# Reworking the hold helper: a small engine instruction in place of an already-met semaphore wait, in both the feed-forward and retention stages

A Trainium2 kernel in raw Bass, reviewed for correctness before it was run.

## The reference

~~~python
import numpy as np
import jax
import jax.numpy as jnp
def _softmax(x, axis=-1):
    return jax.nn.softmax(x, axis=axis)
def _gelu(x):
    return jax.nn.gelu(x, approximate=True)
def _silu(x):
    return jax.nn.silu(x)
def _sigmoid(x):
    return jax.nn.sigmoid(x)
def _layernorm(x, axis=-1, eps=1e-05):
    m = jnp.mean(x, axis=axis, keepdims=True)
    v = jnp.var(x, axis=axis, keepdims=True)
    return (x - m) / jnp.sqrt(v + eps)
def _scatter_add(tgt, idx, src, axis=0):
    return tgt.at[idx].add(src)
def _segment_sum(src, seg, n):
    return jax.ops.segment_sum(src, seg, n)
kernel_name = 'mk_macaron_d1_jaxref_r8_806b67'
def setup_inputs(seed: int=0):
    np.random.seed(seed)
    _w = jnp.asarray
    def _L0_attn_setup():
        import jax, jax.numpy as jnp
        import numpy as np
        L, H, D_MODEL, FFN = (2, 8, 128, 512)
        HD = D_MODEL // H
        SCALE_BASE = 64
        EPS = 1e-05
        def _layernorm(x, w, b):
            mu = x.mean(-1, keepdims=True)
            var = ((x - mu) ** 2).mean(-1, keepdims=True)
            return (x - mu) * jax.lax.rsqrt(var + EPS) * w + b
        def _groupnorm(y, w, b):
            B, S, _ = y.shape
            yg = y.reshape(B, S, H, HD)
            mu = yg.mean(-1, keepdims=True)
            var = ((yg - mu) ** 2).mean(-1, keepdims=True)
            yn = ((yg - mu) * jax.lax.rsqrt(var + EPS)).reshape(B, S, H * HD)
            return yn * w + b
        def _xpos_tables(S):
            scale_vec = (np.arange(0, HD, 2) + 0.4 * HD) / (1.4 * HD)
            power = (np.arange(S, dtype=np.float64) / SCALE_BASE)[:, None]
            scale = scale_vec[None, :] ** power
            half = HD // 2
            inv_freq = 1.0 / 10000.0 ** (np.arange(half, dtype=np.float64) / half)
            ang = np.arange(S, dtype=np.float64)[:, None] * inv_freq[None, :]
            sin, cos = (np.sin(ang), np.cos(ang))
            dup = lambda m: jnp.asarray(np.repeat(m, 2, axis=-1).astype(np.float32))
            return (dup(sin * scale), dup(cos * scale), dup(sin / scale), dup(cos / scale))
        def _rotate_every_two(x):
            x1, x2 = (x[..., ::2], x[..., 1::2])
            return jnp.stack((-x2, x1), axis=-1).reshape(x.shape)
        def _decay_mask(S):
            gammas = 1.0 - np.exp(np.linspace(np.log(1.0 / 32), np.log(1.0 / 64), H))
            n = np.arange(S)[:, None]
            m = np.arange(S)[None, :]
            diff = (n - m).astype(np.float64)
            D = np.where(n >= m, gammas[:, None, None] ** diff[None], 0.0)
            return jnp.asarray(D.astype(np.float32))
        key = jax.random.key(seed)
        ks = jax.random.split(key, 8)
        B, S = (2, 256)
        rn = lambda k, shape, s: jax.random.normal(k, shape, dtype=jnp.float32) * s
        return {'X': rn(ks[0], (B, S, D_MODEL), 1.0), 'ln1_w': jnp.ones((L, D_MODEL), jnp.float32), 'ln1_b': jnp.zeros((L, D_MODEL), jnp.float32), 'ln2_w': jnp.ones((L, D_MODEL), jnp.float32), 'ln2_b': jnp.zeros((L, D_MODEL), jnp.float32), 'WQ': rn(ks[1], (L, H, D_MODEL, HD), 1.0 / D_MODEL), 'WK': rn(ks[2], (L, H, D_MODEL, HD), 1.0 / D_MODEL), 'WV': rn(ks[3], (L, H, D_MODEL, HD), 1.0 / D_MODEL), 'gn_w': jnp.ones((L, D_MODEL), jnp.float32), 'gn_b': jnp.zeros((L, D_MODEL), jnp.float32), 'WG': rn(ks[4], (L, D_MODEL, D_MODEL), 1.0 / D_MODEL), 'WO': rn(ks[5], (L, D_MODEL, D_MODEL), 1.0 / D_MODEL), 'ffn_w1': rn(ks[6], (L, D_MODEL, FFN), 1.0 / np.sqrt(D_MODEL)), 'ffn_b1': jnp.zeros((L, FFN), jnp.float32), 'ffn_w2': rn(ks[7], (L, FFN, D_MODEL), 1.0 / np.sqrt(FFN)), 'ffn_b2': jnp.zeros((L, D_MODEL), jnp.float32)}
    _L0_attn_in = _L0_attn_setup()
    def _L0_ffn_setup():
        import jax, jax.numpy as jnp
        import numpy as np
        NUM_EXPERTS = 8
        TOP_K = 2
        NUM_GRIDS = 8
        INV_DENOM = 0.5
        GRID = np.linspace(-1.2, 0.2, NUM_GRIDS).astype(np.float32)
        LN_EPS = 1e-05
        def _layernorm(x, g, b):
            mu = x.mean(-1, keepdims=True)
            var = x.var(-1, keepdims=True)
            return (x - mu) * jax.lax.rsqrt(var + LN_EPS) * g + b
        def _rswaf(x, grid):
            t = jnp.tanh((x[..., None] - grid) * INV_DENOM)
            return 1.0 - t * t
        key = jax.random.key(seed)
        ks = jax.random.split(key, 8)
        B, S, H, F = (1, 256, 128, 512)
        F2 = F // 2
        E2 = NUM_EXPERTS // 2
        G = NUM_GRIDS
        s = 0.02
        return {'hidden_states': jax.random.normal(ks[0], (B, S, H), jnp.float32), 'gate_W': jax.random.normal(ks[1], (H, NUM_EXPERTS), jnp.float32) * s, 'mlp_W1': jax.random.normal(ks[2], (E2, H, F), jnp.float32) * s, 'mlp_b1': jnp.zeros((E2, F), jnp.float32), 'mlp_W2': jax.random.normal(ks[3], (E2, F, H), jnp.float32) * s, 'mlp_b2': jnp.zeros((E2, H), jnp.float32), 'kan_ln_g0': jnp.ones((E2, H), jnp.float32), 'kan_ln_b0': jnp.zeros((E2, H), jnp.float32), 'kan_sl_W0': jax.random.normal(ks[4], (E2, H * G, F2), jnp.float32) * s, 'kan_sl_b0': jnp.zeros((E2, F2), jnp.float32), 'kan_ln_g1': jnp.ones((E2, F2), jnp.float32), 'kan_ln_b1': jnp.zeros((E2, F2), jnp.float32), 'kan_sl_W1': jax.random.normal(ks[5], (E2, F2 * G, H), jnp.float32) * s, 'kan_sl_b1': jnp.zeros((E2, H), jnp.float32)}
    _L0_ffn_in = _L0_ffn_setup()
    _d = {'L0_attn_X': _L0_attn_in['X'], 'L0_attn_ln1_w': _L0_attn_in['ln1_w'], 'L0_attn_ln1_b': _L0_attn_in['ln1_b'], 'L0_attn_ln2_w': _L0_attn_in['ln2_w'], 'L0_attn_ln2_b': _L0_attn_in['ln2_b'], 'L0_attn_WQ': _L0_attn_in['WQ'], 'L0_attn_WK': _L0_attn_in['WK'], 'L0_attn_WV': _L0_attn_in['WV'], 'L0_attn_gn_w': _L0_attn_in['gn_w'], 'L0_attn_gn_b': _L0_attn_in['gn_b'], 'L0_attn_WG': _L0_attn_in['WG'], 'L0_attn_WO': _L0_attn_in['WO'], 'L0_attn_ffn_w1': _L0_attn_in['ffn_w1'], 'L0_attn_ffn_b1': _L0_attn_in['ffn_b1'], 'L0_attn_ffn_w2': _L0_attn_in['ffn_w2'], 'L0_attn_ffn_b2': _L0_attn_in['ffn_b2'], 'L0_ffn_gate_W': _L0_ffn_in['gate_W'], 'L0_ffn_mlp_W1': _L0_ffn_in['mlp_W1'], 'L0_ffn_mlp_b1': _L0_ffn_in['mlp_b1'], 'L0_ffn_mlp_W2': _L0_ffn_in['mlp_W2'], 'L0_ffn_mlp_b2': _L0_ffn_in['mlp_b2'], 'L0_ffn_kan_ln_g0': _L0_ffn_in['kan_ln_g0'], 'L0_ffn_kan_ln_b0': _L0_ffn_in['kan_ln_b0'], 'L0_ffn_kan_sl_W0': _L0_ffn_in['kan_sl_W0'], 'L0_ffn_kan_sl_b0': _L0_ffn_in['kan_sl_b0'], 'L0_ffn_kan_ln_g1': _L0_ffn_in['kan_ln_g1'], 'L0_ffn_kan_ln_b1': _L0_ffn_in['kan_ln_b1'], 'L0_ffn_kan_sl_W1': _L0_ffn_in['kan_sl_W1'], 'L0_ffn_kan_sl_b1': _L0_ffn_in['kan_sl_b1']}
    _x0 = _d['L0_attn_X']
    _d['L0_attn_X'] = jax.random.normal(jax.random.fold_in(jax.random.key(seed), 1), (8, 512, 128), dtype=_x0.dtype)
    del _x0
    return _d
def reference(L0_attn_X, L0_attn_ln1_w, L0_attn_ln1_b, L0_attn_ln2_w, L0_attn_ln2_b, L0_attn_WQ, L0_attn_WK, L0_attn_WV, L0_attn_gn_w, L0_attn_gn_b, L0_attn_WG, L0_attn_WO, L0_attn_ffn_w1, L0_attn_ffn_b1, L0_attn_ffn_w2, L0_attn_ffn_b2, L0_ffn_gate_W, L0_ffn_mlp_W1, L0_ffn_mlp_b1, L0_ffn_mlp_W2, L0_ffn_mlp_b2, L0_ffn_kan_ln_g0, L0_ffn_kan_ln_b0, L0_ffn_kan_sl_W0, L0_ffn_kan_sl_b0, L0_ffn_kan_ln_g1, L0_ffn_kan_ln_b1, L0_ffn_kan_sl_W1, L0_ffn_kan_sl_b1):
    def _L0_attn_ref(X, ln1_w, ln1_b, ln2_w, ln2_b, WQ, WK, WV, gn_w, gn_b, WG, WO, ffn_w1, ffn_b1, ffn_w2, ffn_b2):
        import jax, jax.numpy as jnp
        import numpy as np
        L, H, D_MODEL, FFN = (2, 8, 128, 512)
        HD = D_MODEL // H
        SCALE_BASE = 64
        EPS = 1e-05
        def _layernorm(x, w, b):
            mu = x.mean(-1, keepdims=True)
            var = ((x - mu) ** 2).mean(-1, keepdims=True)
            return (x - mu) * jax.lax.rsqrt(var + EPS) * w + b
        def _groupnorm(y, w, b):
            B, S, _ = y.shape
            yg = y.reshape(B, S, H, HD)
            mu = yg.mean(-1, keepdims=True)
            var = ((yg - mu) ** 2).mean(-1, keepdims=True)
            yn = ((yg - mu) * jax.lax.rsqrt(var + EPS)).reshape(B, S, H * HD)
            return yn * w + b
        def _xpos_tables(S):
            scale_vec = (np.arange(0, HD, 2) + 0.4 * HD) / (1.4 * HD)
            power = (np.arange(S, dtype=np.float64) / SCALE_BASE)[:, None]
            scale = scale_vec[None, :] ** power
            half = HD // 2
            inv_freq = 1.0 / 10000.0 ** (np.arange(half, dtype=np.float64) / half)
            ang = np.arange(S, dtype=np.float64)[:, None] * inv_freq[None, :]
            sin, cos = (np.sin(ang), np.cos(ang))
            dup = lambda m: jnp.asarray(np.repeat(m, 2, axis=-1).astype(np.float32))
            return (dup(sin * scale), dup(cos * scale), dup(sin / scale), dup(cos / scale))
        def _rotate_every_two(x):
            x1, x2 = (x[..., ::2], x[..., 1::2])
            return jnp.stack((-x2, x1), axis=-1).reshape(x.shape)
        def _decay_mask(S):
            gammas = 1.0 - np.exp(np.linspace(np.log(1.0 / 32), np.log(1.0 / 64), H))
            n = np.arange(S)[:, None]
            m = np.arange(S)[None, :]
            diff = (n - m).astype(np.float64)
            D = np.where(n >= m, gammas[:, None, None] ** diff[None], 0.0)
            return jnp.asarray(D.astype(np.float32))
        B, S, _ = X.shape
        sinq, cosq, sink, cosk = _xpos_tables(S)
        Dm = _decay_mask(S)
        for i in range(L):
            Xn = _layernorm(X, ln1_w[i], ln1_b[i])
            Q = jnp.einsum('bsd,hdk->bhsk', Xn, WQ[i])
            K = jnp.einsum('bsd,hdk->bhsk', Xn, WK[i])
            V = jnp.einsum('bsd,hdk->bhsk', Xn, WV[i])
            Q = Q * cosq + _rotate_every_two(Q) * sinq
            K = K * cosk + _rotate_every_two(K) * sink
            scores = jnp.einsum('bhsk,bhtk->bhst', Q, K) * Dm[None]
            Yh = jnp.einsum('bhst,bhtk->bhsk', scores, V)
            Y = Yh.transpose(0, 2, 1, 3).reshape(B, S, H * HD)
            Y = _groupnorm(Y, gn_w[i], gn_b[i])
            G = jax.nn.silu(Xn @ WG[i])
            Y = G * Y @ WO[i] + X
            Yn = _layernorm(Y, ln2_w[i], ln2_b[i])
            X = jax.nn.silu(Yn @ ffn_w1[i] + ffn_b1[i]) @ ffn_w2[i] + ffn_b2[i] + Y
        return X
    def _L0_ffn_ref(hidden_states, gate_W, mlp_W1, mlp_b1, mlp_W2, mlp_b2, kan_ln_g0, kan_ln_b0, kan_sl_W0, kan_sl_b0, kan_ln_g1, kan_ln_b1, kan_sl_W1, kan_sl_b1):
        import jax, jax.numpy as jnp
        import numpy as np
        NUM_EXPERTS = 8
        TOP_K = 2
        NUM_GRIDS = 8
        INV_DENOM = 0.5
        GRID = np.linspace(-1.2, 0.2, NUM_GRIDS).astype(np.float32)
        LN_EPS = 1e-05
        def _layernorm(x, g, b):
            mu = x.mean(-1, keepdims=True)
            var = x.var(-1, keepdims=True)
            return (x - mu) * jax.lax.rsqrt(var + LN_EPS) * g + b
        def _rswaf(x, grid):
            t = jnp.tanh((x[..., None] - grid) * INV_DENOM)
            return 1.0 - t * t
        B, S, H = hidden_states.shape
        E2, _, F2 = (kan_sl_W0.shape[0], kan_sl_W0.shape[1], kan_sl_W0.shape[2])
        G = NUM_GRIDS
        x = hidden_states.reshape(-1, H)
        T = x.shape[0]
        logits = x @ gate_W
        probs = jax.nn.softmax(logits.astype(jnp.float32), axis=-1)
        rw, sel = jax.lax.top_k(probs, TOP_K)
        rw = rw / rw.sum(axis=-1, keepdims=True)
        w_full = jnp.sum(jax.nn.one_hot(sel, NUM_EXPERTS, dtype=rw.dtype) * rw[..., None], axis=1)
        w_full = w_full.astype(x.dtype)
        h = jnp.einsum('th,ehf->etf', x, mlp_W1) + mlp_b1[:, None, :]
        h = jax.nn.gelu(h, approximate=False)
        mlp_out = jnp.einsum('etf,efh->eth', h, mlp_W2) + mlp_b2[:, None, :]
        grid = jnp.asarray(GRID)
        h0 = _layernorm(x[None], kan_ln_g0[:, None, :], kan_ln_b0[:, None, :])
        basis0 = _rswaf(h0, grid).reshape(E2, T, H * G)
        z = jnp.einsum('eti,eio->eto', basis0, kan_sl_W0) + kan_sl_b0[:, None, :]
        h1 = _layernorm(z, kan_ln_g1[:, None, :], kan_ln_b1[:, None, :])
        basis1 = _rswaf(h1, grid).reshape(E2, T, F2 * G)
        kan_out = jnp.einsum('eti,eio->eto', basis1, kan_sl_W1) + kan_sl_b1[:, None, :]
        expert_out = jnp.concatenate([mlp_out, kan_out], axis=0)
        out = jnp.einsum('eth,te->th', expert_out, w_full)
        return out.reshape(B, S, H)
    x = L0_attn_X
    x = x + 0.5 * _L0_ffn_ref(_layernorm(x, axis=-1), L0_ffn_gate_W, L0_ffn_mlp_W1, L0_ffn_mlp_b1, L0_ffn_mlp_W2, L0_ffn_mlp_b2, L0_ffn_kan_ln_g0, L0_ffn_kan_ln_b0, L0_ffn_kan_sl_W0, L0_ffn_kan_sl_b0, L0_ffn_kan_ln_g1, L0_ffn_kan_ln_b1, L0_ffn_kan_sl_W1, L0_ffn_kan_sl_b1)
    x = x + _L0_attn_ref(_layernorm(x, axis=-1), L0_attn_ln1_w, L0_attn_ln1_b, L0_attn_ln2_w, L0_attn_ln2_b, L0_attn_WQ, L0_attn_WK, L0_attn_WV, L0_attn_gn_w, L0_attn_gn_b, L0_attn_WG, L0_attn_WO, L0_attn_ffn_w1, L0_attn_ffn_b1, L0_attn_ffn_w2, L0_attn_ffn_b2)
    x = x + 0.5 * _L0_ffn_ref(_layernorm(x, axis=-1), L0_ffn_gate_W, L0_ffn_mlp_W1, L0_ffn_mlp_b1, L0_ffn_mlp_W2, L0_ffn_mlp_b2, L0_ffn_kan_ln_g0, L0_ffn_kan_ln_b0, L0_ffn_kan_sl_W0, L0_ffn_kan_sl_b0, L0_ffn_kan_ln_g1, L0_ffn_kan_ln_b1, L0_ffn_kan_sl_W1, L0_ffn_kan_sl_b1)
    return x
_drawn_inputs = setup_inputs
def setup_inputs(seed=0):
    import zlib
    import numpy as np
    out = dict(_drawn_inputs(seed))
    spreads = {'L0_attn_ln1_w': (1.0, 0.6),
     'L0_attn_ln1_b': (0.0, 0.8),
     'L0_attn_ln2_w': (1.0, 0.2),
     'L0_attn_ln2_b': (0.0, 0.1),
     'L0_attn_gn_w': (1.0, 0.6),
     'L0_attn_gn_b': (0.0, 0.8),
     'L0_attn_ffn_b1': (0.0, 0.1),
     'L0_attn_ffn_b2': (0.0, 0.1),
     'L0_ffn_mlp_b1': (0.0, 0.782),
     'L0_ffn_mlp_b2': (0.0, 0.1),
     'L0_ffn_kan_ln_g0': (1.0, 0.6),
     'L0_ffn_kan_ln_b0': (0.0, 2.0),
     'L0_ffn_kan_sl_b0': (0.0, 0.413),
     'L0_ffn_kan_ln_g1': (1.0, 0.6),
     'L0_ffn_kan_ln_b1': (0.0, 0.8),
     'L0_ffn_kan_sl_b1': (0.0, 0.1)}
    factors = {'L0_attn_WQ': 8.0,
     'L0_attn_WK': 8.0,
     'L0_attn_WV': 8.0,
     'L0_attn_WG': 8.0,
     'L0_attn_WO': 8.0,
     'L0_ffn_mlp_W1': 2.945}
    for name, (base, spread) in spreads.items():
        noise = np.random.default_rng([zlib.crc32(name.encode()), seed]).standard_normal(out[name].shape)
        drawn = base * np.exp(spread * noise) if base else spread * noise
        out[name] = jnp.asarray(drawn.astype(out[name].dtype))
    for name, factor in factors.items():
        out[name] = (out[name] * factor).astype(out[name].dtype)
    return out
~~~

## The kernel before

This version passed the check below.

Parts that the change does not touch are left out, as marked.

~~~python
from contextlib import ExitStack
import concourse.bass as bass
import numpy as np
from concourse import mybir
F32 = mybir.dt.float32
ACT = mybir.ActivationFunctionType
ALU = mybir.AluOpType
AX_X = mybir.AxisListType.X
P = 128
EPS = 1e-5
NE = 4
NG = 8
FM = 512
F2 = 256
T = 1024
TC = T // P
NT = 4
BANK = 512
RING = 6
L0 = NG
L1 = 2 * NG
SLABS = L0 + L1
LOOK = 4
NL = 2
NH = 8
HD = P // NH
S = 512
NC = S // P
NB = 8
SLOTS = 2
NEG_HALF_GRID = -0.5 * np.linspace(-1.2, 0.2, NG).astype(np.float32)
COLS = {}
_at = 0
for _name, _n in (("gate", 8), ("kan_g0", NE), ("kan_b0", NE), ("kan_g1", 2 * NE), ("kan_b1", 2 * NE),
                  ("mlp_b1", 4 * NE), ("mlp_b2", NE), ("ln1_w", NL), ("ln1_b", NL), ("ln2_w", NL), ("ln2_b", NL),
                  ("gn_w", NL), ("gn_b", NL), ("ffn_b1", 4 * NL), ("neg_half_grid", NG), ("head_mask", NH),
                  ("decay_chunk", 1)):
    COLS[_name] = (_at, _at + _n)
    _at += _n
NCOLS = _at
def build(nc, A):
    ctx = ExitStack()
    with ctx:
        def sb(name, shape, stack=ctx):
            return stack.enter_context(nc.sbuf_tensor(name, shape, F32))
        def sem(name):
            return ctx.enter_context(nc.semaphore(name))
        small_in = sem("small_in")
        x_all = sb("x_all", [P, NB * NC, P])
        cols = sb("cols", [P, NCOLS])
        ident = sb("ident", [P, P])
        ones = sb("ones", [P, P])
        neg_half = sb("neg_half", [P, 64])
        tril = sb("tril", [P, 8, 8])
        w0 = sb("w0", [P, NE, NG, F2])
        w1 = sb("w1", [P, NE, 2, NG, P])
        mw1 = sb("mw1", [P, NE, FM])
        mw2 = sb("mw2", [P, NE, 4, P])
        z_bias = sb("z_bias", [P, NE, 2])
        o_bias = sb("o_bias", [P, NE])
        scale0 = sb("scale0", [P, NE])
        bias0 = sb("bias0", [P, NE, NG])
        scale1 = sb("scale1", [P, 2 * NE])
        bias1 = sb("bias1", [P, 2 * NE, NG])
        psum = ctx.enter_context(nc.psum_tensor("psum", [P, 8, BANK], F32))
        def hold(eng):
            eng.wait_ge(small_in, 64)
        def col(name, i=0, n=1):
            a = COLS[name][0] + i
            return cols[:, a:a + n]
        with ExitStack() as tmp:
            kan_rows = sb("kan_rows", [1, NE, F2 + P], tmp)
            row_mean = sb("row_mean", [P, NE, NG], tmp)
            bias_mean = sb("bias_mean", [1, NE], tmp)
            x_in = sem("x_in")
            w0_in = [sem(f"w0_in{e}") for e in range(NE)]
            w1_in = sem("w1_in")
            mlp_in = sem("mlp_in")
            prep_step = sem("prep_step")
            w0_centred = sem("w0_centred")
            sums_done = sem("sums_done")
            prep_done = sem("prep_done")
            with nc.Block() as block:
                @block.sync
                def _(sp):
                    for dst, src in ((cols[:], A["cols"]), (ident[:], A["ident"]), (tril[:], A["tril"]),
                                     (kan_rows[:], A["kan_rows"])):
                        sp.dma_start(dst, src).then_inc(small_in, 16)
                    for e in range(NE):
                        sp.dma_start(w0[:, e], A["w0"][:, e]).then_inc(w0_in[e], 16)
                    sp.dma_start(x_all[:], A["x"]).then_inc(x_in, 16)
                    sp.dma_start(w1[:], A["w1"]).then_inc(w1_in, 16)
                    sp.dma_start(mw1[:], A["mw1"]).then_inc(mlp_in, 16)
                    sp.dma_start(mw2[:], A["mw2"]).then_inc(mlp_in, 16)
                    sp.wait_ge(x_in, 16)
                    sp.wait_ge(mlp_in, 32)
                @block.vector
                def _(dve):
                    done = [0]
                    def step(ins):
                        done[0] += 1
                        ins.then_inc(prep_step, 1)
                        dve.wait_ge(prep_step, done[0])
                    nc.vector.memset(ones[:], 1.0).then_inc(prep_done, 1)
                    nc.vector.memset(neg_half[:], -0.5).then_inc(prep_done, 1)
                    dve.wait_ge(small_in, 64)
                    nc.vector.tensor_scalar(scale0[:], col("kan_g0", 0, NE), 0.5, None, ALU.mult).then_inc(prep_done, 1)
                    nc.vector.tensor_scalar(scale1[:], col("kan_g1", 0, 2 * NE), 0.5, None,
                                            ALU.mult).then_inc(prep_done, 1)
                    nc.vector.scalar_tensor_tensor(
                        out=bias0[:], in0=col("kan_b0", 0, NE).unsqueeze(2).to_broadcast([P, NE, NG]), scalar=0.5,
                        in1=col("neg_half_grid", 0, NG).unsqueeze(1).to_broadcast([P, NE, NG]),
                        op0=ALU.mult, op1=ALU.add).then_inc(prep_done, 1)
                    nc.vector.scalar_tensor_tensor(
                        out=bias1[:], in0=col("kan_b1", 0, 2 * NE).unsqueeze(2).to_broadcast([P, 2 * NE, NG]),
                        scalar=0.5, in1=col("neg_half_grid", 0, NG).unsqueeze(1).to_broadcast([P, 2 * NE, NG]),
                        op0=ALU.mult, op1=ALU.add).then_inc(prep_done, 1)
                    rows = kan_rows[:, :, 0:F2]
                    step(nc.vector.tensor_reduce(bias_mean[:], rows, AX_X, ALU.add))
                    step(nc.vector.tensor_scalar(bias_mean[:], bias_mean[:], 1.0 / F2, None, ALU.mult))
                    nc.vector.tensor_tensor(rows, rows, bias_mean[:].unsqueeze(2).to_broadcast([1, NE, F2]),
                                            ALU.subtract).then_inc(w0_centred, 1)
                    for e in range(NE):
                        dve.wait_ge(w0_in[e], 16)
                        step(nc.vector.tensor_reduce(row_mean[:, e], w0[:, e], AX_X, ALU.add))
                        step(nc.vector.tensor_scalar(row_mean[:, e], row_mean[:, e], 1.0 / F2, None, ALU.mult))
                        nc.vector.tensor_tensor(w0[:, e], w0[:, e],
# ... lines 128 to 157 left out
        def feed_forward(tag):
            tmp = ExitStack()
            with tmp:
# ... lines 161 to 202 left out
                shifted = sem(f"shifted_{tag}")
                exp_done = sem(f"exp_done_{tag}")
                tanh_done = sem(f"tanh_done_{tag}")
                basis_ready = sem(f"basis_ready_{tag}")
                slab_used = sem(f"slab_used_{tag}")
                hid_done = sem(f"hid_done_{tag}")
                gelu_done = sem(f"gelu_done_{tag}")
                hid_used = sem(f"hid_used_{tag}")
                z_sq_ready = sem(f"z_sq_ready_{tag}")
                zc_ready = sem(f"zc_ready_{tag}")
                z_sum_ready = sem(f"z_sum_ready_{tag}")
                z_var_done = sem(f"z_var_done_{tag}")
                z_var_ready = sem(f"z_var_ready_{tag}")
                z_rstd_ready = sem(f"z_rstd_ready_{tag}")
                diag_ready = sem(f"diag_ready_{tag}")
                bc_done = sem(f"bc_done_{tag}")
                n1_ready = sem(f"n1_ready_{tag}")
                eo_ready = sem(f"eo_ready_{tag}")
                eo_turned = sem(f"eo_turned_{tag}")
                acc_done = sem(f"acc_done_{tag}")
                DVE_STEPS = 16
                with nc.Block() as block:
                    @block.gpsimd
                    def _(pool):
                        with pool.Fori(0, NT) as i:
                            nc.gpsimd.tensor_copy(acc[:], x_all[:, bass.ds(i * TC, TC), :]).then_inc(x_copied, 1)
                            for k in range(2):
                                pool.wait_ge(var_asked, i * 2 + k + 1)
                                nc.gpsimd.tensor_tensor(rstd[:], var_eps[:], neg_half[:, 0:TC],
                                                        ALU.pow).then_inc(rstd_given, 1)
                            for e in range(NE):
                                pool.wait_ge(z_sq_ready, i * 2 * NE + 2 * e + 2)
                                nc.gpsimd.tensor_tensor(z_sq[:, 0], z_sq[:, 0], z_sq[:, 1],
                                                        ALU.add).then_inc(z_sum_ready, 1)
                                pool.wait_ge(z_var_ready, i * NE + e + 1)
                                nc.gpsimd.tensor_tensor(z_rstd[:], z_var[:], neg_half[:, 0:TC],
                                                        ALU.pow).then_inc(z_rstd_ready, 1)
                            hold(pool)
                            pool.wait_ge(acc_done, (i + 1) * 2 * NE)
                            nc.gpsimd.tensor_copy(x_all[:, bass.ds(i * TC, TC), :], acc[:]).then_inc(x_stored, 1)
                            pool.wait_ge(x_stored, i + 1)
                    @block.vector
                    def _(dve):
                        with dve.Fori(0, NT) as i:
                            done = [0]
                            def step(ins):
                                done[0] += 1
                                ins.then_inc(dve_step, 1)
                                dve.wait_ge(dve_step, i * DVE_STEPS + done[0])
                            def normalise(dst, src, k):
                                for c in range(TC):
                                    last = nc.vector.bn_stats(stats[:, c], src[:, c])
                                hold(dve)
                                step(last)
                                for c in range(TC):
                                    last = nc.vector.bn_aggr(mean_var[:, c], stats[:, c])
                                step(last)
                                nc.vector.tensor_scalar(var_eps[:], mean_var[:, :, 1], EPS, None,
                                                        ALU.add).then_inc(var_asked, 1)
                                dve.wait_ge(rstd_given, i * 2 + k + 1)
                                for c in range(TC):
                                    last = nc.vector.tensor_scalar(dst[:, c], src[:, c], mean_var[:, c, 0:1],
                                                                   rstd[:, c:c + 1], ALU.subtract, ALU.mult)
                                last.then_inc(norm_ready, 1)
                                dve.wait_ge(norm_ready, i * 2 + k + 1)
                            dve.wait_ge(x_copied, i + 1)
                            normalise(a_tok, acc, 0)
                            normalise(n_tok, a_tok, 1)
                            dve.wait_ge(logits_done, i + 1)
                            step(nc.vector.tensor_reduce(top[:], ps_logit, AX_X, ALU.max))
                            nc.vector.tensor_tensor(probs[:], ps_logit, top[:].unsqueeze(2).to_broadcast([P, TC, 8]),
                                                    ALU.subtract).then_inc(shifted, 1)
                            dve.wait_ge(exp_done, i + 1)
                            step(nc.vector.tensor_reduce(e_sum[:], probs[:], AX_X, ALU.add))
                            step(nc.vector.reciprocal(e_sum[:], e_sum[:]))
                            step(nc.vector.tensor_tensor(probs[:], probs[:],
                                                         e_sum[:].unsqueeze(2).to_broadcast([P, TC, 8]), ALU.mult))
                            pj = probs[:].unsqueeze(2).to_broadcast([P, TC, 8, 8])
                            pi = probs[:].unsqueeze(3).to_broadcast([P, TC, 8, 8])
                            nc.vector.tensor_tensor(above[:], pj, pi, ALU.is_gt)
                            step(nc.vector.tensor_tensor(equal[:], pj, pi, ALU.is_equal))
                            step(nc.vector.tensor_tensor(equal[:], equal[:],
                                                         tril[:].unsqueeze(1).to_broadcast([P, TC, 8, 8]), ALU.mult))
                            step(nc.vector.tensor_tensor(above[:], above[:], equal[:], ALU.add))
                            step(nc.vector.tensor_reduce(rank[:], above[:], AX_X, ALU.add))
                            step(nc.vector.scalar_tensor_tensor(out=gates[:], in0=rank[:], scalar=1.5, in1=probs[:],
                                                                op0=ALU.is_lt, op1=ALU.mult))
                            step(nc.vector.tensor_reduce(e_sum[:], gates[:], AX_X, ALU.add))
                            step(nc.vector.reciprocal(e_sum[:], e_sum[:]))
                            step(nc.vector.scalar_tensor_tensor(
                                out=gates[:], in0=gates[:], scalar=0.5,
# ... lines 294 to 299 left out
                            def accumulate(e, kan):
                                n = 2 * e + kan
                                dve.wait_ge(eo_turned, i * 2 * NE + n + 1)
                                for c in range(TC):
                                    g = (NE if kan else 0) + e
                                    last = nc.vector.scalar_tensor_tensor(
                                        out=acc[:, c], in0=ps_ht[:, c], scalar=gates[:, c, g:g + 1],
                                        in1=acc[:, c], op0=ALU.mult, op1=ALU.add)
                                last.then_inc(acc_done, 1)
                                dve.wait_ge(acc_done, i * 2 * NE + n + 1)
                            for e in range(NE):
                                for s in range(L0):
# ... lines 312 to 315 left out
                                nc.vector.tensor_scalar(z_var[:], ps_var, 1.0 / F2, EPS, ALU.mult,
                                                        ALU.add).then_inc(z_var_ready, 1)
                                dve.wait_ge(z_rstd_ready, i * NE + e + 1)
                                nc.vector.tensor_tensor(diag[:], ident[:].unsqueeze(1).to_broadcast([P, TC, P]),
# ... lines 320 to 332 left out
                    def _(act):
                        with act.Fori(0, NT) as i:
# ... lines 335 to 341 left out
                            def tanh(e, s):
                                k = e * SLABS + s
                                act.wait_ge(slab_used, i * NE * SLABS + k + 1)
                                if s < L0:
                                    src, sc, bi = n_t[:], scale0[:, e:e + 1], bias0[:, e, s:s + 1]
                                else:
                                    m, g = divmod(s - L0, NG)
                                    if g == 0:
# ... lines 350 to 368 left out
                            for e in range(NE):
                                for s in range(LOOK if e else 0, L0):
                                    tanh(e, s)
                                act.wait_ge(slab_used, i * NE * SLABS + e * SLABS + L0 + RING)
# ... lines 373 to 394 left out
                    def _(pe):
                        pe.sem_inc(slab_used, RING)
                        pe.sem_inc(hid_used, 2)
                        with pe.Fori(0, NT) as i:
                            pe.wait_ge(norm_ready, i * 2 + 1)
                            pe.wait_ge(acc_done, i * 2 * NE)
                            for c in range(TC):
                                last = nc.tensor.transpose(ps_ht[:, c], a_tok[:, c], ident[:])
# ... lines 403 to 415 left out
                            def slab(e, s):
                                k = e * SLABS + s
                                pe.wait_ge(basis_ready, i * NE * SLABS + k + 1)
                                for m in range(2 if s < L0 else 1):
                                    for b in range(2):
                                        rhs = ring[:, k % RING, b * BANK:(b + 1) * BANK]
                                        if s < L0:
                                            last = nc.tensor.matmul(psum[:, 2 * m + b], w0[:, e, s, m * P:(m + 1) * P],
                                                                    rhs, start=(s == 0), stop=(s == L0 - 1))
                                        else:
                                            q, g = divmod(s - L0, NG)
                                            last = nc.tensor.matmul(psum[:, 6 + b], w1[:, e, q, g, :], rhs,
                                                                    start=(s == L0), stop=(s == SLABS - 1))
                                last.then_inc(slab_used, 1)
                            def mlp_up(e, j):
                                if j:
                                    pe.wait_ge(gelu_done, i * 4 * NE + 4 * e + j)
                                else:
                                    pe.wait_ge(acc_done, i * 2 * NE + 2 * e)
                                for b in range(2):
                                    last = nc.tensor.matmul(psum[:, 4 + b], mw1[:, e, j * P:(j + 1) * P],
# ... lines 437 to 447 left out
                            def turn_out(e, kan):
                                n = 2 * e + kan
                                pe.wait_ge(eo_ready, i * 2 * NE + n + 1)
                                pe.wait_ge(acc_done, i * 2 * NE + n)
                                for c in range(TC):
                                    last = nc.tensor.transpose(ps_ht[:, c], eo[:, c * P:(c + 1) * P], ident[:])
# ... lines 454 to 488 left out
        def retention():
            tmp = ExitStack()
            with tmp:
# ... lines 492 to 540 left out
                x_put = sems("x_put")
                u_ready = sems("u_ready")
                var_asked = sems("r_var_asked")
                rstd_given = sems("r_rstd_given")
# ... lines 545 to 564 left out
                y_row = sems("y_row")
                y_turned = sems("y_turned")
                y_col = sems("y_col")
                gy_ready = sems("gy_ready")
                wo_done = sems("wo_done")
                u2_ready = sems("u2_ready")
                ub_ready = sems("ub_ready")
                n2_row = sems("n2_row")
                n2_turned = sems("n2_turned")
                n2_col = sems("n2_col")
                h_done = sems("h_done")
                h_ready = sems("h_ready")
                w2_done = sems("w2_done")
                ITER = NB // SLOTS
                R_STEPS = SLOTS * (2 + NL * 13)
                with nc.Block() as block:
                    @block.sync
                    def _(sp):
                        n = 0
                        for dst, name in ((wq, "wq"), (wk, "wk"), (wv, "wv"), (wg, "wg"), (wo, "wo"), (fw1, "fw1"),
                                          (fw2, "fw2"), (b2_rows, "b2_rows"), (cos_q, "cos_q"), (sin_q, "sin_q"),
                                          (cos_k, "cos_k"), (sin_k, "sin_k"), (decay_q, "decay_q"),
                                          (decay_k, "decay_k"), (decay_qk, "decay_qk"), (same_head, "same_head")):
                            sp.dma_start(dst[:], A[name]).then_inc(r_in, 16)
                            n += 1
                        assert n == 16
                        sp.wait_ge(r_in, 16 * n)
                    @block.gpsimd
                    def _(pool):
                        pool.wait_ge(r_in, 256)
                        with pool.Fori(0, ITER) as i:
                            def power(s, n):
                                pool.wait_ge(var_asked[s], i * 7 + n)
                                m = NC * NH if n in (3, 6) else NC
                                nc.gpsimd.tensor_tensor(rstd[s][:, 0:m], var_eps[s][:, 0:m], neg_half[:, 0:m],
                                                        ALU.pow).then_inc(rstd_given[s], 1)
                            for s in range(SLOTS):
                                hold(pool)
                                pool.wait_ge(n2_turned[s], i * NL)
                                nc.gpsimd.tensor_copy(row[s][:], x_all[:, bass.ds(i * SLOTS * NC + s * NC, NC), :]
                                                      ).then_inc(x_got[s], 1)
                            for s in range(SLOTS):
                                power(s, 1)
                            for l in range(NL):
                                n = i * NL + l + 1
                                for s in range(SLOTS):
                                    power(s, 2 + 3 * l)
                                for s in range(SLOTS):
                                    pool.wait_ge(q_ready[s], n)
                                    nc.gpsimd.tensor_tensor(
                                        qd[s][:].rearrange("p (c t) -> p c t", t=P),
                                        q[s][:].rearrange("p (c t) -> p c t", t=P),
                                        decay_q[:].unsqueeze(1).to_broadcast([P, NC, P]),
                                        ALU.mult).then_inc(qd_ready[s], 1)
                                for c in range(NC):
                                    for s in range(SLOTS):
                                        if c == 0:
                                            pool.wait_ge(k_ready[s], n)
                                            pool.wait_ge(w2_done[s], n - 1)
                                        else:
                                            pool.wait_ge(sc_done[s], (i * NL + l) * NC + c)
                                        nc.gpsimd.tensor_tensor(
                                            k_head[s], k[s][:, c * P:(c + 1) * P].unsqueeze(1).to_broadcast([P, NH, P]),
                                            col("head_mask", 0, NH).unsqueeze(2).to_broadcast([P, NH, P]),
                                            ALU.mult).then_inc(kh_ready[s], 1)
                                for s in range(SLOTS):
                                    power(s, 3 + 3 * l)
                                for s in range(SLOTS):
                                    pool.wait_ge(u2_ready[s], n)
                                    power(s, 4 + 3 * l)
                                    nc.gpsimd.tensor_tensor(part[s][:].rearrange("p (c f) -> p c f", f=P), u[s][:],
                                                            b2_rows[:, l].unsqueeze(1).to_broadcast([P, NC, P]),
                                                            ALU.add).then_inc(ub_ready[s], 1)
                            for s in range(SLOTS):
                                hold(pool)
                                pool.wait_ge(u_ready[s], (i + 1) * (NL + 1))
                                xs = x_all[:, bass.ds(i * SLOTS * NC + s * NC, NC), :]
                                nc.gpsimd.tensor_tensor(xs, xs, u[s][:], ALU.add).then_inc(x_put[s], 1)
                            for s in range(SLOTS):
                                pool.wait_ge(x_put[s], i + 1)
                    @block.vector
                    def _(dve):
                        dve.wait_ge(r_in, 256)
                        for w, w_rot in ((wq, wq_rot), (wk, wk_rot)):
                            pairs = w[:].rearrange("p l (n two) -> p l n two", two=2)
                            rot = w_rot[:].rearrange("p l (n two) -> p l n two", two=2)
                            nc.vector.tensor_scalar(rot[:, :, :, 0], pairs[:, :, :, 1], -1.0, None,
                                                    ALU.mult).then_inc(rot_done, 1)
                            nc.vector.tensor_copy(rot[:, :, :, 1], pairs[:, :, :, 0]).then_inc(rot_done, 1)
                        with dve.Fori(0, ITER) as i:
                            done = [0]
                            def step(ins):
                                done[0] += 1
                                ins.then_inc(r_step, 1)
                                dve.wait_ge(r_step, i * R_STEPS + done[0])
                            def normalise(s, dst, src, n, ready, value):
                                for c in range(NC):
                                    last = nc.vector.bn_stats(stats[s][:, c], src[:, c])
                                hold(dve)
                                step(last)
                                for c in range(NC):
                                    last = nc.vector.bn_aggr(mean_var[s][:, c], stats[s][:, c])
                                step(last)
                                nc.vector.tensor_scalar(var_eps[s][:, 0:NC], mean_var[s][:, :, 1], EPS, None,
                                                        ALU.add).then_inc(var_asked[s], 1)
                                def rest():
                                    dve.wait_ge(rstd_given[s], i * 7 + n)
                                    for c in range(NC):
                                        last = nc.vector.tensor_scalar(dst[:, c], src[:, c], mean_var[s][:, c, 0:1],
                                                                       rstd[s][:, c:c + 1], ALU.subtract, ALU.mult)
                                    last.then_inc(ready, 1)
                                    dve.wait_ge(ready, value)
                                return rest
                            def both(f):
                                rests = [f(s) for s in range(SLOTS)]
                                for r in rests:
                                    r()
                            def first(s):
                                dve.wait_ge(x_got[s], i + 1)
                                dve.wait_ge(x_put[s], i)
                                return normalise(s, u[s], row[s], 1, u_ready[s], i * (NL + 1) + 1)
                            both(first)
                            for l in range(NL):
                                n = i * NL + l + 1
                                both(lambda s: normalise(s, row[s], u[s], 2 + 3 * l, n1_row[s], n))
                                for s in range(SLOTS):
                                    dve.wait_ge(q_done[s], n)
                                    nc.vector.tensor_tensor(part[s][:], bank(s, 1), cos_q[:], ALU.mult)
                                    step(nc.vector.tensor_tensor(q[s][:], bank(s, 2), sin_q[:], ALU.mult))
                                    nc.vector.tensor_tensor(q[s][:], q[s][:], part[s][:], ALU.add
                                                            ).then_inc(q_ready[s], 1)
                                    dve.wait_ge(q_ready[s], n)
                                    dve.wait_ge(k_done[s], n)
                                    nc.vector.tensor_tensor(part[s][:], bank(s, 3), cos_k[:], ALU.mult)
                                    step(nc.vector.tensor_tensor(k[s][:], bank(s, 0), sin_k[:], ALU.mult))
                                    nc.vector.tensor_tensor(k[s][:], k[s][:], part[s][:], ALU.add
                                                            ).then_inc(k_ready[s], 1)
                                for s in range(SLOTS):
# ... lines 703 to 715 left out
                                for s in range(SLOTS):
# ... lines 717 to 720 left out
                                    step(nc.vector.scalar_tensor_tensor(
                                        out=state[s][:, 2], in0=state[s][:, 1], scalar=col("decay_chunk"),
                                        in1=state[s][:, 2], op0=ALU.mult, op1=ALU.add))
                                    nc.vector.scalar_tensor_tensor(
                                        out=state[s][:, 3], in0=state[s][:, 2], scalar=col("decay_chunk"),
                                        in1=state[s][:, 3], op0=ALU.mult, op1=ALU.add).then_inc(state_ready[s], 1)
                                for c in range(1, NC):
                                    for s in range(SLOTS):
                                        decay(s, c)
                                def group_norm(s):
# ... lines 731 to 733 left out
                                    sq = part[s][:].rearrange("p (g f) -> p g f", f=HD)
                                    step(nc.vector.tensor_reduce(mean[s][:], y, AX_X, ALU.add))
                                    step(nc.vector.tensor_scalar(mean[s][:], mean[s][:], 1.0 / HD, None, ALU.mult))
                                    step(nc.vector.tensor_tensor(
                                        yc, y, mean[s][:].unsqueeze(2).to_broadcast([P, NC * NH, HD]), ALU.subtract))
                                    step(nc.vector.tensor_tensor(sq, yc, yc, ALU.mult))
                                    step(nc.vector.tensor_reduce(var_eps[s][:], sq, AX_X, ALU.add))
                                    nc.vector.tensor_scalar(var_eps[s][:], var_eps[s][:], 1.0 / HD, EPS, ALU.mult,
                                                            ALU.add).then_inc(var_asked[s], 1)
                                    def rest():
                                        dve.wait_ge(rstd_given[s], i * 7 + 3 + 3 * l)
# ... lines 745 to 754 left out
                                def second(s):
                                    dve.wait_ge(wo_done[s], n)
                                    nc.vector.tensor_tensor(u[s][:], bank_c(s, 1), u[s][:], ALU.add
                                                            ).then_inc(u2_ready[s], 1)
                                    dve.wait_ge(u2_ready[s], n)
# ... lines 760 to 762 left out
                                for s in range(SLOTS):
                                    dve.wait_ge(w2_done[s], n)
                                    dve.wait_ge(ub_ready[s], n)
                                    nc.vector.tensor_tensor(u[s][:], bank_c(s, 3),
                                                            part[s][:].rearrange("p (c f) -> p c f", f=P), ALU.add
                                                            ).then_inc(u_ready[s], 1)
                                    dve.wait_ge(u_ready[s], i * (NL + 1) + l + 2)
                            assert done[0] == R_STEPS, done
                    @block.scalar
                    def _(act):
                        act.wait_ge(r_in, 256)
                        with act.Fori(0, ITER) as i:
                            for l in range(NL):
# ... lines 776 to 789 left out
                                for s in range(SLOTS):
                                    act.wait_ge(n2_turned[s], n)
                                    nc.scalar.activation(col_in[s][:], bank(s, 2), ACT.Identity, bias=col("ln2_b", l),
                                                         scale=col("ln2_w", l)).then_inc(n2_col[s], 1)
# ... lines 794 to 799 left out
                    def _(pe):
                        pe.wait_ge(r_in, 256)
                        pe.wait_ge(rot_done, 4)
                        with pe.Fori(0, ITER) as i:
# ... lines 804 to 809 left out
                            for l in range(NL):
# ... lines 811 to 816 left out
                                for s in range(SLOTS):
                                    pe.wait_ge(n1_col[s], n)
                                    product(bank(s, 1), wq[:, l], col_in[s][:])
                                    product(bank(s, 2), wq_rot[:, l], col_in[s][:]).then_inc(q_done[s], 1)
                                    pe.wait_ge(u_ready[s], i * (NL + 1) + l + 1)
                                    product(bank(s, 3), wk[:, l], col_in[s][:])
                                    product(bank(s, 0), wk_rot[:, l], col_in[s][:]).then_inc(k_done[s], 1)
# ... lines 824 to 831 left out
                                def score(s, c):
                                    pe.wait_ge(kh_ready[s], at + c + 1)
                                    if c == 0:
                                        pe.wait_ge(g_ready[s], n)
                                    else:
                                        pe.wait_ge(sc_ready[s], at + c)
                                    for h in range(NH):
# ... lines 839 to 881 left out
                                for s in range(SLOTS):
                                    pe.wait_ge(n2_row[s], n)
                                    turn(bank_c(s, 2), row[s], n2_turned[s])
                                for j in range(4):
                                    for s in range(SLOTS):
# ... lines 887 to 914 left out
def constants():
# ... lines 916 to 923 left out
    def by_feature(m):
        return np.ascontiguousarray(np.tile(np.repeat(m, 2, axis=-1).T, (NH, 1)).astype(np.float32))
# ... lines 926 to 940 left out
STAGES = 3
def kernel(**inputs):
# ... lines 943 to 975 left out
    args = {k[3:]: nc.dram_tensor(k, v.shape, F32, kind="ExternalInput").ap() for k, v in arrays.items()}
    args["out"] = nc.dram_tensor("out", (P, NB * NC, P), F32, kind="ExternalOutput").ap()
# ... lines 978 to 983 left out
~~~

## The change

The helper `hold` used to make VectorE or GpSimd wait on `small_in`, which has long since reached 64. It now issues a tiny instruction on the same engine: a memset of `idle_dve`, or a one-column add into `idle_pool`. Each call moves behind the real wait beside it, so the idle instruction stands between that wait and the `bn_aggr`, copy or add that follows. No result depends on the two scratch tensors.

~~~diff
--- before.py
+++ after.py
@@ -50,8 +50,10 @@
         cols = sb("cols", [P, NCOLS])
         ident = sb("ident", [P, P])
         ones = sb("ones", [P, P])
         neg_half = sb("neg_half", [P, 64])
+        idle_dve = sb("idle_dve", [P, 2])
+        idle_pool = sb("idle_pool", [P, 2])
         tril = sb("tril", [P, 8, 8])
         w0 = sb("w0", [P, NE, NG, F2])
         w1 = sb("w1", [P, NE, 2, NG, P])
         mw1 = sb("mw1", [P, NE, FM])
@@ -63,9 +65,12 @@
         scale1 = sb("scale1", [P, 2 * NE])
         bias1 = sb("bias1", [P, 2 * NE, NG])
         psum = ctx.enter_context(nc.psum_tensor("psum", [P, 8, BANK], F32))
         def hold(eng):
-            eng.wait_ge(small_in, 64)
+            if eng is nc.vector:
+                nc.vector.memset(idle_dve[:], 0.0)
+            else:
+                nc.gpsimd.tensor_tensor(idle_pool[:, 0:1], neg_half[:, 0:1], neg_half[:, 1:2], ALU.add)
         def col(name, i=0, n=1):
             a = COLS[name][0] + i
             return cols[:, a:a + n]
         with ExitStack() as tmp:
@@ -236,10 +241,10 @@
                                                         ALU.add).then_inc(z_sum_ready, 1)
                                 pool.wait_ge(z_var_ready, i * NE + e + 1)
                                 nc.gpsimd.tensor_tensor(z_rstd[:], z_var[:], neg_half[:, 0:TC],
                                                         ALU.pow).then_inc(z_rstd_ready, 1)
+                            pool.wait_ge(acc_done, (i + 1) * 2 * NE)
                             hold(pool)
-                            pool.wait_ge(acc_done, (i + 1) * 2 * NE)
                             nc.gpsimd.tensor_copy(x_all[:, bass.ds(i * TC, TC), :], acc[:]).then_inc(x_stored, 1)
                             pool.wait_ge(x_stored, i + 1)
                     @block.vector
                     def _(dve):
@@ -251,10 +256,10 @@
                                 dve.wait_ge(dve_step, i * DVE_STEPS + done[0])
                             def normalise(dst, src, k):
                                 for c in range(TC):
                                     last = nc.vector.bn_stats(stats[:, c], src[:, c])
+                                step(last)
                                 hold(dve)
-                                step(last)
                                 for c in range(TC):
                                     last = nc.vector.bn_aggr(mean_var[:, c], stats[:, c])
                                 step(last)
                                 nc.vector.tensor_scalar(var_eps[:], mean_var[:, :, 1], EPS, None,
@@ -598,10 +603,10 @@
                                 m = NC * NH if n in (3, 6) else NC
                                 nc.gpsimd.tensor_tensor(rstd[s][:, 0:m], var_eps[s][:, 0:m], neg_half[:, 0:m],
                                                         ALU.pow).then_inc(rstd_given[s], 1)
                             for s in range(SLOTS):
+                                pool.wait_ge(n2_turned[s], i * NL)
                                 hold(pool)
-                                pool.wait_ge(n2_turned[s], i * NL)
                                 nc.gpsimd.tensor_copy(row[s][:], x_all[:, bass.ds(i * SLOTS * NC + s * NC, NC), :]
                                                       ).then_inc(x_got[s], 1)
                             for s in range(SLOTS):
                                 power(s, 1)
@@ -635,10 +640,10 @@
                                     nc.gpsimd.tensor_tensor(part[s][:].rearrange("p (c f) -> p c f", f=P), u[s][:],
                                                             b2_rows[:, l].unsqueeze(1).to_broadcast([P, NC, P]),
                                                             ALU.add).then_inc(ub_ready[s], 1)
                             for s in range(SLOTS):
+                                pool.wait_ge(u_ready[s], (i + 1) * (NL + 1))
                                 hold(pool)
-                                pool.wait_ge(u_ready[s], (i + 1) * (NL + 1))
                                 xs = x_all[:, bass.ds(i * SLOTS * NC + s * NC, NC), :]
                                 nc.gpsimd.tensor_tensor(xs, xs, u[s][:], ALU.add).then_inc(x_put[s], 1)
                             for s in range(SLOTS):
                                 pool.wait_ge(x_put[s], i + 1)
@@ -659,10 +664,10 @@
                                 dve.wait_ge(r_step, i * R_STEPS + done[0])
                             def normalise(s, dst, src, n, ready, value):
                                 for c in range(NC):
                                     last = nc.vector.bn_stats(stats[s][:, c], src[:, c])
+                                step(last)
                                 hold(dve)
-                                step(last)
                                 for c in range(NC):
                                     last = nc.vector.bn_aggr(mean_var[s][:, c], stats[s][:, c])
                                 step(last)
                                 nc.vector.tensor_scalar(var_eps[s][:, 0:NC], mean_var[s][:, :, 1], EPS, None,
~~~

## The check

The check is the build for the chip, then a run in the instruction-level simulator with its race detector on. The run must end, and the outputs must be finite and agree with the reference within bounds. The ways it can end:

A. it passes
B. a data race: two accesses to the same memory (SBUF, PSUM or DRAM) that nothing orders, a PSUM bank conflict among them
C. a semaphore race: a wait that different increments can meet, or an increment or clear that is not ordered with a wait and can change what the wait sees
D. deadlock or hang: instructions wait on each other for ever, whether the build finds the cycle, the simulator stops, or the run times out
E. NaN or inf turns up in an output or on the way
F. wrong values: finite, but they differ from the reference by more than the check allows
G. a read of memory that was never written or still holds another tile's data, or an access out of bounds
H. the build refuses the kernel: no space, an operand or instruction that the hardware rules do not allow, or a check of the builder such as low-precision accumulation
I. the chip stops the program with an error

## The review, before the run

**Lost ordering.** The old `hold` waited for `small_in >= 64`. VectorE still runs `dve.wait_ge(small_in, 64)` in the preparation block, before it signals anyone about the work that follows. GpSimd reads `cols` only through `col("head_mask", 0, NH)`, after `pool.wait_ge(k_ready[s], n)`. That increment comes from VectorE, so the loads are ordered before the read transitively. No real dependency hung on the removed wait.

**Moved waits.** In VectorE's `normalise`, `step(last)` still precedes `bn_aggr`, so `stats` is complete when it is read. On GpSimd, the waits on `acc_done`, `n2_turned` and `u_ready` still precede the copy or add that needs them. Each engine takes its instructions in order, so an idle instruction between wait and consumer cannot let the consumer pass the wait.

**Counts.** `hold` never calls `step` and increments nothing. `DVE_STEPS = 16` and `R_STEPS = SLOTS * (2 + NL * 13)`, which is 56, stay right, and so does `assert done[0] == R_STEPS`. No wait value changed and each wait moved only past a `hold`, which increments nothing, so no new cycle can form.

**`idle_dve`.** Only VectorE writes it and nothing reads it. Each memset is followed by the `bn_aggr` group and `step(last)`. The kernel already relies on the last instruction of a group covering the earlier ones. Slot 0's memset is therefore complete before slot 1's, and each trip is closed off the same way.

**`idle_pool` in the feed-forward stage.** There is one write per trip, followed by the copy with `x_stored` and `pool.wait_ge(x_stored, i + 1)`. The four trips are ordered.

**`idle_pool` in the retention stage.** This place deserves the least trust.
- `hold(pool)` runs for s = 0 and s = 1 in the opening loop and again in the closing loop.
- Between the two opening writes stand the `row[0]` copy and `pool.wait_ge(n2_turned[1], i * NL)`. That wait is met from the previous trip, or is zero on trip 0.
- Between the closing pair, `u_ready[1]` does not depend on slot 0's idle add.
- Each pair is thus two writes of `idle_pool[:, 0:1]` by one engine, with program order alone between them, eight pairs over four trips.
- Opening to closing is ordered by the handshakes in between, and trip to trip by the `x_put` waits.

The Trainium skill's GPSIMD Engine Reference gives each Q7 core a fixed 16 partitions, and warns about reading partitions another core wrote. Here both writes of any partition come from the same core, in order, and nobody reads them. The hazard the VectorE page measures is likewise a read after a write. A detector that demands a semaphore for a same-engine write after write would still object. The old code's `dve.wait_ge(q_ready[s], n)` before `part[s]` is rewritten shows its author guarding a same-engine write after read.

**Engine dispatch.** `eng is nc.vector` needs the block's argument to be the same object as `nc.vector`. Otherwise VectorE's calls would emit GpSimd instructions from the vector block. The listing uses the two names interchangeably but does not prove identity.

**Uninitialised reads.** The GpSimd add reads `neg_half[:, 0:1]` and `neg_half[:, 1:2]`. All 64 columns were memset in preparation, before any `power` use, and nobody writes them later. `idle_pool` column 1 is never touched.

**Space and legality.** Two `[P, 2]` float32 tensors cost 8 bytes per partition each. Long-lived tensors come to about 98 KiB. The temporaries are partly hidden, but 16 bytes matter only if the space was already full. Addresses stay 4-byte aligned, and the operands are plain float32 in SBUF.

**Numerics.** No arithmetic on live data changes.

The weak place is a write-after-write on scratch, in order on one engine and never read. That most likely counts as ordered.

Chances: A 0.63, B 0.23, C 0.02, D 0.02, E 0.01, F 0.02, G 0.01, H 0.05, I 0.01.

Forecast: A

## The result

The version failed with a data race.

~~~text
RaceCondition: Single-core race (core 0)
WRITE(idle_pool) without proper synchronization with prior op WRITE(idle_pool) which is Pool instruction #61, but this WRITE is only synchronized with Pool instructions through #60.
Prior Instruction I-2538 :  PL TensorTensor wait:S[n2_turned_0]>=R[Pool_tmp_2535] out=[dt.float32@idle_pool_set:[[2, 128], [1, 1]]] in=[dt.float32@neg_half_set:[[64, 128], [1, 1]], dt.float32@neg_half_set+1:[[64, 128], [1, 1]]] op=AluOpType.add 
Current Instruction I-2549 :  PL TensorTensor wait:S[n2_turned_1]>=R[Pool_tmp_2535] out=[dt.float32@idle_pool_set:[[2, 128], [1, 1]]] in=[dt.float32@neg_half_set:[[64, 128], [1, 1]], dt.float32@neg_half_set+1:[[64, 128], [1, 1]]] op=AluOpType.add 
~~~

## The repair

A later version passed the same check. Against the failing version:

~~~diff
--- before.py
+++ after.py
@@ -45,37 +45,38 @@
             return stack.enter_context(nc.sbuf_tensor(name, shape, F32))
         def sem(name):
             return ctx.enter_context(nc.semaphore(name))
         small_in = sem("small_in")
         x_all = sb("x_all", [P, NB * NC, P])
         cols = sb("cols", [P, NCOLS])
         ident = sb("ident", [P, P])
         ones = sb("ones", [P, P])
         neg_half = sb("neg_half", [P, 64])
-        idle_dve = sb("idle_dve", [P, 2])
-        idle_pool = sb("idle_pool", [P, 2])
+        idle = sb("idle", [P, 64])
+        idle_word = iter(range(64))
         tril = sb("tril", [P, 8, 8])
         w0 = sb("w0", [P, NE, NG, F2])
         w1 = sb("w1", [P, NE, 2, NG, P])
         mw1 = sb("mw1", [P, NE, FM])
         mw2 = sb("mw2", [P, NE, 4, P])
         z_bias = sb("z_bias", [P, NE, 2])
         o_bias = sb("o_bias", [P, NE])
         scale0 = sb("scale0", [P, NE])
         bias0 = sb("bias0", [P, NE, NG])
         scale1 = sb("scale1", [P, 2 * NE])
         bias1 = sb("bias1", [P, 2 * NE, NG])
         psum = ctx.enter_context(nc.psum_tensor("psum", [P, 8, BANK], F32))
         def hold(eng):
+            k = next(idle_word)
             if eng is nc.vector:
-                nc.vector.memset(idle_dve[:], 0.0)
+                nc.vector.memset(idle[:, k:k + 1], 0.0)
             else:
-                nc.gpsimd.tensor_tensor(idle_pool[:, 0:1], neg_half[:, 0:1], neg_half[:, 1:2], ALU.add)
+                nc.gpsimd.tensor_tensor(idle[:, k:k + 1], neg_half[:, 0:1], neg_half[:, 1:2], ALU.add)
         def col(name, i=0, n=1):
             a = COLS[name][0] + i
             return cols[:, a:a + n]
         with ExitStack() as tmp:
             kan_rows = sb("kan_rows", [1, NE, F2 + P], tmp)
             row_mean = sb("row_mean", [P, NE, NG], tmp)
             bias_mean = sb("bias_mean", [1, NE], tmp)
             x_in = sem("x_in")
             w0_in = [sem(f"w0_in{e}") for e in range(NE)]
~~~

## Why

**The fault.** The new GpSimd branch of `hold` always writes the same word and signals nothing: `nc.gpsimd.tensor_tensor(idle_pool[:, 0:1], neg_half[:, 0:1], neg_half[:, 1:2], ALU.add)`. The old `hold` was only a wait and wrote no memory, so these writes are new conflicts.

In the opening loop of the retention stage, `for s in range(SLOTS)` unrolls to this order on GpSimd:

1. wait on `n2_turned[0]`, idle add into `idle_pool[:, 0:1]`;
2. copy into `row[0]`, which increments `x_got[0]`;
3. wait on `n2_turned[1]`, idle add into `idle_pool[:, 0:1]` again;
4. copy into `row[1]`, which increments `x_got[1]`.

Between the two adds GpSimd waits only for `n2_turned[1]` to reach `i * NL`. That value was reached before step 1's add was issued, or is zero on the first trip, so meeting it says nothing about that add. The copy's `x_got[0]` would cover the add, but GpSimd does not wait for it there.

The message matches. The two instructions carry `S[n2_turned_0]` and `S[n2_turned_1]`. The prior add is `Pool instruction #61`, and the second is `only synchronized with Pool instructions through #60`. The detector did not accept GpSimd's issue order as ordering between these two writes.

**Why the other `hold` calls differ.** The feed-forward add is followed in each trip by a copy and `pool.wait_ge(x_stored, i + 1)`. VectorE's memset is followed by the `bn_aggr` group and `step(last)`, whose wait covers it. The closing loop of the retention stage repeats the faulty pattern: `u_ready[1]` does not depend on slot 0's idle add. By the same reasoning that pair would be reported too, but the run stopped at the first (not run).

**The repair.** `idle = sb("idle", [P, 64])`, `idle_word = iter(range(64))` and `k = next(idle_word)` give every traced call of `hold` its own column. The GpSimd line that writes `idle[:, k:k + 1]` then removes both the opening and the closing pair. Each loop body is traced once, so a call rewrites its own word only on a later trip. For GpSimd's calls, `pool.wait_ge(x_put[s], i + 1)` at the end of the trip, or `x_stored` in the feed-forward stage, stands between; for VectorE's calls, the wait in `step(last)` does.

This cures the conflict by removing the overlap. It adds no ordering; the waits already in the loops separate the trips. Sharing one tensor between the engines is safe because both draw from one iterator.

Changing the VectorE memset to one column has nothing to do with the reported race. Merging the two tensors into one is likewise incidental.

A smaller repair would give the two slots different columns of the existing `[P, 2]` `idle_pool`, by passing `s` to `hold`. The handshakes already order the opening loop against the closing one (not run).

**Not settled.** The message does not name the trip. The printed lines alone do not account for the count of 61: parts of the kernel are left out, and how the detector counts is not shown.

## On a chip

Very likely only the checker objects. Per the Trainium skill's GPSIMD Engine Reference, each core keeps its own 16 partitions and starts the next instruction after its share of the last, so both writes of a partition come from one core in order. By the code, both adds store -0.5 + -0.5 and nothing reads `idle_pool`, so the order could not change a result anyway.

## The review in hindsight

The review found the exact pair, listed the wait between the two adds, and wrote that there was "program order alone between them". It even noted that a detector "that demands a semaphore for a same-engine write after write would still object". It then forecast A, giving B 0.23.

The step that went wrong is the closing one: "That most likely counts as ordered." It answered a question about silicon, where the argument from core and partition is sound. The check is a detector that follows semaphores, and how it treats one engine's program order was assumed.

The code had some evidence. The review quoted `dve.wait_ge(q_ready[s], n)` as a same-engine guard. GpSimd itself waits for its own `x_stored` and `x_put` at the end of each trip, and `step` makes VectorE wait for its own increments. A kernel that passed this check while VectorE and GpSimd wait on their own results suggests that the detector wants such waits on those engines. It does not show this for every engine: the accumulating matmuls in `slab` write one bank again and again with no wait on the previous matmul. The review also relied on such waits to clear `idle_dve` and the feed-forward add, so the retention pairs, which have no such wait between them, deserved the opposite verdict.

## What to carry to other kernels

When a wait on VectorE or GpSimd is replaced by a dummy instruction, treat its scratch output as a real buffer: list every write and find the semaphore wait or explicit drain between each two that overlap. The race detector here reported two writes by one engine to a word that nothing reads, with only issue order between them. A wait that was already met before the first write does not order that write before the next. Here, giving each traced call its own word removed the conflict, with the loop's own waits separating the trips. One source line inside a Python `for` makes several traced calls, so a word per source line would not have been enough.
